# Degree-normalised adjacency product with residual add and layer normalisation

A Trainium2 kernel in raw Bass, and a series of changes to it. Each change is traced through the code, then its result is given.

The kernel walks 32 tiles of 128 output rows; SP, helped by ACT for tile 0, loads each adjacency tile in four row quarters into a two-slot buffer, with column groups of 1024 on the partition quadrants. ACT sums the signs of each quarter and scales it by the square root of the positive count, DVE adds the mask and transposes 32 by 32 blocks into `incT`, and PE multiplies by x into one PSUM bank per slot. Tiles 0 and 1 use fp32 products only; from tile 2 on most blocks are split into a rounded high part, made by ACT and Pool, and a low remainder made by Pool. DVE divides by the degree, adds the residual row and normalises, with Pool supplying the powers. Counting semaphores, with targets computed from the tile number, order all engines and every reuse of a slot.

## The reference

~~~python
import numpy as np
import jax
import jax.numpy as jnp
def _softmax(x, axis=-1):
    return jax.nn.softmax(x, axis=axis)
def _gelu(x):
    return jax.nn.gelu(x, approximate=True)
def _silu(x):
    return jax.nn.silu(x)
def _sigmoid(x):
    return jax.nn.sigmoid(x)
def _layernorm(x, axis=-1, eps=1e-05):
    m = jnp.mean(x, axis=axis, keepdims=True)
    v = jnp.var(x, axis=axis, keepdims=True)
    return (x - m) / jnp.sqrt(v + eps)
def _scatter_add(tgt, idx, src, axis=0):
    return tgt.at[idx].add(src)
def _segment_sum(src, seg, n):
    return jax.ops.segment_sum(src, seg, n)
kernel_name = 'mk_adj_resnorm_d1_adj_r2_c579a3'
def setup_inputs(seed: int=0):
    np.random.seed(seed)
    _w = jnp.asarray
    def _rec_inputs():
        import jax
        import jax.numpy as jnp
        _gk = jax.random.key(seed)
        x = -0.0002928 + 1 * jax.random.normal(jax.random.fold_in(_gk, 1), (4096, 256), jnp.float32)
        _a = jax.random.bernoulli(jax.random.fold_in(_gk, 2), 0.00195312, (4096, 4096))
        _a = jnp.logical_or(_a, jnp.swapaxes(_a, -1, -2))
        _a = jnp.logical_or(_a, jnp.eye(4096, dtype=bool))
        _af = _a.astype(jnp.float32)
        _af = _af * jax.random.uniform(jax.random.fold_in(_gk, 3), (4096, 4096), jnp.float32, 0.05, 5.41998)
        adj = _af
        return (x, adj)
    x, adj = _rec_inputs()
    def _L0_gnn_setup():
        import jax, jax.numpy as jnp
        import numpy as np
        N = 4096
        D = 256
        EPS = 1e-12
        key = jax.random.key(seed)
        k1, k2 = jax.random.split(key)
        cur = jax.random.normal(k1, (N, D), dtype=jnp.float32)
        incidence_m = jax.random.normal(k2, (N, N), dtype=jnp.float32)
        return {'cur': cur, 'incidence_m': incidence_m}
    _L0_gnn_all = _L0_gnn_setup()
    _L0_gnn_in = {k: v for k, v in _L0_gnn_all.items() if k in ()}
    del _L0_gnn_all
    return {'x': x, 'adj': adj}
def reference(x, adj):
    import jax
    import jax.numpy as jnp
    def _L0_gnn_ref(cur, incidence_m):
        import jax, jax.numpy as jnp
        import numpy as np
        N = 4096
        D = 256
        EPS = 1e-12
        mask = incidence_m > 0
        head = jax.lax.stop_gradient(mask.astype(incidence_m.dtype))
        head = head / jnp.maximum(jnp.sqrt(jnp.sum(head * head, axis=-1, keepdims=True)), EPS)
        inc = incidence_m + head
        edge_fea = inc @ cur
        edge_degree = jnp.sum(inc, axis=-1, keepdims=True)
        return edge_fea / edge_degree
    x = _layernorm(x + _L0_gnn_ref(x, adj), axis=-1)
    return x
_drawn_inputs = setup_inputs
def setup_inputs(seed=0):
    import zlib
    import numpy as np
    out = dict(_drawn_inputs(seed))
    spreads = {}
    factors = {}
    for name, (base, spread) in spreads.items():
        noise = np.random.default_rng([zlib.crc32(name.encode()), seed]).standard_normal(out[name].shape)
        drawn = base * np.exp(spread * noise) if base else spread * noise
        out[name] = jnp.asarray(drawn.astype(out[name].dtype))
    for name, factor in factors.items():
        out[name] = (out[name] * factor).astype(out[name].dtype)
    return out
~~~

## The kernel

This version passes the check below.

~~~python
import concourse.bass as bass
from concourse import mybir
from contextlib import ExitStack
def gnn_resnorm_kernel(nc: bass.Bass, x: bass.AP, adj: bass.AP, out: bass.AP):
    fp32 = mybir.dt.float32
    fp32r = mybir.dt.float32r
    bf16 = mybir.dt.bfloat16
    ALU = mybir.AluOpType
    ACT = mybir.ActivationFunctionType
    P = 128
    N, D = x.shape
    TILES = N // P
    SQ = 32
    G = P // SQ
    COLS = N // G
    B = COLS // SQ
    NATIVE = 4
    SPLIT = B - NATIVE
    EPS = 1e-5
    SIGN_SCALE = 2.0 ** 60
    SIGN_BIAS = -2.0 ** -90
    FOUR_DMAS = 16 * G
    PORT_ORDER = [0, 2, 1, 3]
    adj_v = adj.rearrange("(t q r) (g c) -> t g r q c", q=G, r=SQ, g=G)
    x_v = x.rearrange("(g b j) d -> g j b d", g=G, j=SQ)
    x_rows = x.rearrange("(t p) d -> t p d", p=P)
    out_rows = out.rearrange("(t p) d -> t p d", p=P)
    ctx = ExitStack()
    with ctx:
        def sb(name, shape, dt):
            return ctx.enter_context(nc.sbuf_tensor(name, shape, dt))
        def pb(name, shape, dt):
            return ctx.enter_context(nc.psum_tensor(name, shape, dt))
        def sem(name):
            return ctx.enter_context(nc.semaphore(name))
        raw = sb("raw", [P, 2, G, COLS], fp32)
        inc = sb("inc", [P, G, COLS], fp32)
        incT = sb("incT", [P, 2, B, G, SQ], fp32)
        x_split = sb("x_split", [P, SPLIT, 2, D], fp32r)
        x_native = sb("x_native", [P, NATIVE, D], fp32)
        inc_split0 = sb("inc_split0", [P, 2, SPLIT, G, SQ], fp32r)
        with nc.sbuf_tensor("x_stage", [P, SPLIT, D], fp32) as x_stage:
            pass
        inc_split1 = sb("inc_split1", [P, 2, SPLIT, G, SQ], fp32r)
        inc_split = [inc_split0, inc_split1]
        rows = sb("rows", [P, 6, D], fp32)
        xres = rows[:, 0:2, :]
        y = rows[:, 2:4, :]
        result = rows[:, 4:6, :]
        sign_out = sb("sign_out", [P, COLS], bf16)
        part_sums = sb("part_sums", [P, 2, 2, G], fp32)
        count = sb("count", [P, 2, G], fp32)
        norm = sb("norm", [P, 2, G], fp32)
        half = sb("half", [P, G], fp32)
        minus_half = sb("minus_half", [P, 1], fp32)
        sign_bias = sb("sign_bias", [P, 1], fp32)
        table_load = sb("table_load", [P, 1], fp32)
        quad_sum = sb("quad_sum", [P, P], fp32)
        own_quarter = sb("own_quarter", [P, G], fp32)
        deg_pick = sb("deg_pick", [P, G], fp32)
        deg = sb("deg", [P, 1], fp32)
        rdeg = sb("rdeg", [P, 1], fp32)
        stats = sb("stats", [P, 6], fp32)
        stats_seen = sb("stats_seen", [P, 1], fp32)
        mean_var = sb("mean_var", [P, 2, 2], fp32)
        var_eps = sb("var_eps", [P, 2], fp32)
        rstd = sb("rstd", [P, 2], fp32)
        scaled = [pb(f"scaled{i}", [P, COLS], fp32) for i in range(2)]
        edge = [pb(f"edge{i}", [P, 512], fp32) for i in range(2)]
        sums = [pb(f"sums{i}", [P, 512], fp32) for i in range(2)]
        first_sums = [sums[0], sums[1], edge[0], edge[1]]
        raw_in = [[sem(f"raw_in{s}{k}") for k in range(G)] for s in range(2)]
        x_in = [sem(f"x_in{i}") for i in range(4)]
        x_native_in = sem("x_native_in")
        x_hi_by_act = sem("x_hi_by_act")
        x_lo_by_pool = sem("x_lo_by_pool")
        x_lo_by_dve = sem("x_lo_by_dve")
        xres_in = [sem(f"xres_in{s}") for s in range(2)]
        consts_ready = sem("consts_ready")
        const_step = sem("const_step")
        signs_ready = sem("signs_ready")
        first_summed = sem("first_summed")
        first_count = sem("first_count")
        first_norm = sem("first_norm")
        summed = sem("summed")
        count_ready = sem("count_ready")
        norm_ready = sem("norm_ready")
        scaled_ready = sem("scaled_ready")
        inc_ready = sem("inc_ready")
        incT_ready = sem("incT_ready")
        hi_by_act = sem("hi_by_act")
        hi_by_pool = sem("hi_by_pool")
        lo_by_pool = sem("lo_by_pool")
        native_done = sem("native_done")
        hi_used = sem("hi_used")
        edge_ready = sem("edge_ready")
        dve_step = sem("dve_step")
        y_ready = sem("y_ready")
        var_ready = sem("var_ready")
        rstd_ready = sem("rstd_ready")
        result_ready = sem("result_ready")
        stored = [sem(f"stored{s}") for s in range(2)]
        block = ctx.enter_context(nc.Block())
        PAIRS = TILES // 2
        FIRST_SPLIT = 2
        X_AT = [0, 7, 14, 21, SPLIT]
        X_LO_POOL = [0, 1]
        X_LO_DVE = [2, 3]
        ACT_HI = [0, 2, 3]
        POOL_HI = [1]
        def x_part(c, h):
            return x_split[:, X_AT[c]:X_AT[c + 1], h, :]
        def x_staged(c):
            return x_stage[:, X_AT[c]:X_AT[c + 1], :]
        def hi_of(s, q):
            return inc_split[s][:, 0, :, q, :]
        def lo_of(s, q):
            return inc_split[s][:, 1, :, q, :]
        def steps_to(t):
            return 5 * t - FIRST_SPLIT if t >= FIRST_SPLIT else 4 * t
        def load_piece(eng, t, s, k, g):
            eng.dma_start(raw[SQ * g:SQ * (g + 1), s, k, :], adj_v[t, g, :, k, :]).then_inc(raw_in[s][k], 16)
        @block.sync
        def _(sp):
            def load_quarter(t, s, k, reuse):
                if reuse:
                    sp.wait_ge(inc_ready, G * t - 2 * G + k + 1)
                for g in PORT_ORDER:
                    load_piece(sp, t, s, k, g)
            def load_residual(t, s, reuse):
                if reuse:
                    sp.wait_ge(y_ready, t - 1)
                sp.dma_start(xres[:, s, :], x_rows[t]).then_inc(xres_in[s], 16)
            def store(t, s):
                sp.wait_ge(result_ready, t + 1)
                sp.dma_start(out_rows[t], result[:, s, :]).then_inc(stored[s], 16)
            for k in range(G):
                for g in (0, 1):
                    load_piece(sp, 0, 0, k, g)
            for g in PORT_ORDER:
                sp.dma_start(x_native[SQ * g:SQ * (g + 1), :, :], x_v[g, :, SPLIT:B, :]).then_inc(x_native_in, 16)
            for k in range(G):
                load_quarter(1, 1, k, False)
            for c in range(4):
                for g in PORT_ORDER:
                    sp.dma_start(x_stage[SQ * g:SQ * (g + 1), X_AT[c]:X_AT[c + 1], :],
                                 x_v[g, :, X_AT[c]:X_AT[c + 1], :]).then_inc(x_in[c], 16)
            for s in range(2):
                load_residual(s, s, False)
            for s in range(2):
                for k in range(G):
                    load_quarter(2 + s, s, k, True)
            with sp.Fori(2, PAIRS) as u:
                for s in range(2):
                    t = 2 * u + s
                    for k in range(G):
                        load_quarter(t, s, k, True)
                    store(t - 4, s)
                    load_residual(t - 2, s, True)
            for s in range(2):
                store(TILES - 4 + s, s)
                load_residual(TILES - 2 + s, s, True)
            for s in range(2):
                store(TILES - 2 + s, s)
            for s in range(2):
                sp.wait_ge(stored[s], 16 * PAIRS)
        @block.scalar
        def _(act):
            def sign_quarter(t, s, u, q, first=False, reuse=True):
                act.wait_ge(raw_in[s][q], (u + 1) * FOUR_DMAS)
                if not first:
                    act.wait_ge(signs_ready, G * t + q)
                if q == 0 and reuse:
                    act.wait_ge(summed, t - 2)
                nc.scalar.activation(sign_out[:, :], raw[:, s, q, :], ACT.Sign, scale=SIGN_SCALE,
                                     bias=SIGN_BIAS, accum_out=part_sums[:, s, 1, q:q + 1]).then_inc(signs_ready, 1)
            def scale_quarter(t, s, q, first=False):
                if first:
                    act.wait_ge(first_norm, q + 1)
                elif q == 0:
                    act.wait_ge(norm_ready, t)
                if not first or q >= 2:
                    act.wait_ge(inc_ready, G * t + q - 1)
                nc.scalar.mul(scaled[q % 2][:, :], raw[:, s, q, :], norm[:, s, q:q + 1]).then_inc(scaled_ready, 1)
            def round_quarter(t, s, q, reuse=True, staged=False):
                if reuse and not staged:
                    act.wait_ge(hi_used, t - 1 - FIRST_SPLIT)
                if staged:
                    act.wait_ge(edge_ready, t - 1)
                    act.wait_ge(x_lo_by_pool, len(X_LO_POOL))
                    act.wait_ge(x_lo_by_dve, len(X_LO_DVE))
                act.wait_ge(incT_ready, G * t + q + 1)
                nc.scalar.copy(hi_of(s, q), incT[:, s, 0:SPLIT, q, :]).then_inc(hi_by_act, 1)
            def split_x_hi(c):
                act.wait_ge(x_in[c], FOUR_DMAS)
                nc.scalar.copy(x_part(c, 0), x_staged(c)).then_inc(x_hi_by_act, 1)
            def tile(t, s, u, signs1=True, signs2=True, reuse=True, staged=False):
                scale_quarter(t, s, 2)
                if signs1:
                    sign_quarter(t + 1, 1 - s, u + s, 2)
                    sign_quarter(t + 1, 1 - s, u + s, 3)
                round_quarter(t, s, 0, reuse, staged)
                scale_quarter(t, s, 3)
                if signs2:
                    sign_quarter(t + 2, s, u + 1, 0)
                if signs1:
                    scale_quarter(t + 1, 1 - s, 0)
                round_quarter(t, s, 2, reuse, staged)
                if signs2:
                    sign_quarter(t + 2, s, u + 1, 1)
                if signs1:
                    scale_quarter(t + 1, 1 - s, 1)
                round_quarter(t, s, 3, reuse, staged)
            for k in range(G):
                for g in (2, 3):
                    load_piece(act, 0, 0, k, g)
            act.wait_ge(consts_ready, 1)
            nc.scalar.activation(table_load[:, :], sign_bias[:, :], ACT.Sign)
            sign_quarter(0, 0, 0, 0, first=True, reuse=False)
            sign_quarter(0, 0, 0, 1, reuse=False)
            scale_quarter(0, 0, 0, first=True)
            sign_quarter(0, 0, 0, 2, reuse=False)
            scale_quarter(0, 0, 1, first=True)
            sign_quarter(0, 0, 0, 3, reuse=False)
            scale_quarter(0, 0, 2, first=True)
            scale_quarter(0, 0, 3, first=True)
            for q in range(G):
                sign_quarter(1, 1, 0, q, reuse=False)
            for q in range(G):
                scale_quarter(1, 1, q)
            for c in range(4):
                split_x_hi(c)
            for q in range(G):
                sign_quarter(2, 0, 1, q, reuse=False)
            scale_quarter(2, 0, 0)
            scale_quarter(2, 0, 1)
            sign_quarter(3, 1, 1, 0)
            sign_quarter(3, 1, 1, 1)
            tile(2, 0, 1, reuse=False)
            tile(3, 1, 1, staged=True)
            with act.Fori(2, PAIRS - 1) as u:
                tile(2 * u, 0, u)
                tile(2 * u + 1, 1, u)
            tile(TILES - 2, 0, PAIRS - 1, signs2=False)
            tile(TILES - 1, 1, PAIRS - 1, signs1=False, signs2=False)
        @block.gpsimd
        def _(pool):
            nc.gpsimd.memset(quad_sum[:, :], 0.0).then_inc(const_step, 1)
            nc.gpsimd.memset(half[:, :], 0.5)
            nc.gpsimd.memset(minus_half[:, :], -0.5)
            nc.gpsimd.memset(sign_bias[:, :], SIGN_BIAS)
            nc.gpsimd.memset(own_quarter[:, :], 0.0).then_inc(const_step, 1)
            pool.wait_ge(const_step, 2)
            for g in range(G):
                v = quad_sum[:, :].rearrange("p (g j) -> p g j", g=G)
                nc.gpsimd.affine_select(out=v, in_=v, compare_op=ALU.not_equal, fill=0.5, base=-SQ * g,
                                        pattern=[[0, G], [-1, SQ]], channel_multiplier=1).then_inc(const_step, 1)
                pool.wait_ge(const_step, 3 + g)
            for g in range(G):
                last = nc.gpsimd.memset(own_quarter[SQ * g:SQ * (g + 1), g:g + 1], 2.0)
            last.then_inc(consts_ready, 1)
            def norm_of(t, s):
                pool.wait_ge(count_ready, t)
                nc.gpsimd.tensor_tensor(norm[:, s, :], count[:, s, :], half[:, :], ALU.pow).then_inc(norm_ready, 1)
            def rstd_of(t, s):
                pool.wait_ge(var_ready, t + 1)
                nc.gpsimd.tensor_tensor(rstd[:, s:s + 1], var_eps[:, s:s + 1], minus_half[:, :],
                                        ALU.pow).then_inc(rstd_ready, 1)
            def low_quarter(t, s, q, reuse=False, behind=None):
                if reuse:
                    pool.wait_ge(edge_ready, t - 1)
                if behind is not None:
                    pool.wait_ge(incT_ready, G * t + behind + 1)
                t_split = t - FIRST_SPLIT
                if q in ACT_HI:
                    pool.wait_ge(hi_by_act, len(ACT_HI) * t_split + ACT_HI.index(q) + 1)
                else:
                    pool.wait_ge(hi_by_pool, len(POOL_HI) * t_split + POOL_HI.index(q) + 1)
                nc.gpsimd.tensor_tensor(lo_of(s, q), incT[:, s, 0:SPLIT, q, :], hi_of(s, q).bitcast(fp32),
                                        ALU.subtract).then_inc(lo_by_pool, 1)
            def round_quarter(t, s, q):
                nc.gpsimd.tensor_scalar(hi_of(s, q), incT[:, s, 0:SPLIT, q, :], 1.0, 1.0,
                                        ALU.mult, ALU.mult).then_inc(hi_by_pool, 1)
            def split_x_lo(c):
                pool.wait_ge(x_hi_by_act, c + 1)
                nc.gpsimd.tensor_tensor(x_part(c, 1), x_staged(c), x_part(c, 0).bitcast(fp32),
                                        ALU.subtract).then_inc(x_lo_by_pool, 1)
            def tile(t, s, reuse=True, staged=False, more=True):
                if more:
                    norm_of(t + 1, 1 - s)
                if staged:
                    pool.wait_ge(x_hi_by_act, len(X_AT) - 1)
                    pool.wait_ge(x_lo_by_dve, len(X_LO_DVE))
                low_quarter(t, s, 0, reuse, behind=1)
                round_quarter(t, s, 1)
                rstd_of(t - 2, s)
                low_quarter(t, s, 1)
                low_quarter(t, s, 2)
                low_quarter(t, s, 3)
            for q in range(G):
                pool.wait_ge(first_count, q + 1)
                nc.gpsimd.tensor_tensor(norm[:, 0, q:q + 1], count[:, 0, q:q + 1], half[:, 0:1],
                                        ALU.pow).then_inc(first_norm, 1)
            norm_of(1, 1)
            for c in X_LO_POOL:
                split_x_lo(c)
            norm_of(2, 0)
            tile(2, 0, reuse=False)
            tile(3, 1, staged=True)
            with pool.Fori(2, PAIRS - 1) as u:
                tile(2 * u, 0)
                tile(2 * u + 1, 1)
            tile(TILES - 2, 0)
            tile(TILES - 1, 1, more=False)
            for s in range(2):
                rstd_of(TILES - 2 + s, s)
        @block.vector
        def _(dve):
            def split_x_lo(c):
                dve.wait_ge(x_hi_by_act, c + 1)
                nc.vector.tensor_tensor(x_part(c, 1), x_staged(c), x_part(c, 0).bitcast(fp32),
                                        ALU.subtract).then_inc(x_lo_by_dve, 1)
            def first_count_of(q):
                dve.wait_ge(first_summed, q + 1)
                nc.vector.tensor_scalar(count[:, 0, q:q + 1], first_sums[q][:, 0:1], float(N // 2), 1.0,
                                        ALU.add, ALU.max).then_inc(first_count, 1)
            def count_of(t, s):
                dve.wait_ge(summed, t)
                nc.vector.tensor_scalar(count[:, s, :], sums[s][:, G:2 * G], float(N // 2), 1.0,
                                        ALU.add, ALU.max).then_inc(count_ready, 1)
            def inc_quarter(t, s, q, reuse=True, reuse_deg=True):
                if reuse:
                    dve.wait_ge(incT_ready, G * t - G + q + 1)
                if reuse_deg and q == 0:
                    dve.wait_ge(summed, t)
                dve.wait_ge(scaled_ready, G * t + q + 1)
                nc.vector.scalar_tensor_tensor(inc[:, q, :], raw[:, s, q, :], 0.0, scaled[q % 2][:, :],
                                               ALU.is_gt, ALU.add,
                                               accum_out=part_sums[:, s, 0, q:q + 1]).then_inc(inc_ready, 1)
            def transpose_quarter(t, s, q, slot_split=True, reuse_slot=True):
                if q == 0:
                    if slot_split:
                        dve.wait_ge(lo_by_pool, G * (t - FIRST_SPLIT) - G)
                    elif reuse_slot:
                        dve.wait_ge(edge_ready, t - 1)
                    if slot_split:
                        dve.wait_ge(native_done, t - 1 - FIRST_SPLIT)
                dve.wait_ge(inc_ready, G * t + q + 1)
                nc.vector.transpose(incT[:, s, :, q, :],
                                    inc[:, q, :].rearrange("p (b j) -> p b j", j=SQ)).then_inc(incT_ready, 1)
            def residual(t, s, u, native=False):
                def step(ins):
                    ins.then_inc(dve_step, 1)
                def after(k):
                    dve.wait_ge(dve_step, steps_to(t) + k - (1 if native and k > 2 else 0))
                dve.wait_ge(summed, t + 2)
                step(nc.vector.scalar_tensor_tensor(deg_pick[:, :], sums[s][:, 0:G], 1.0, own_quarter[:, :],
                                                    ALU.mult, ALU.mult, accum_out=deg[:, :]))
                yield
                after(1)
                step(nc.vector.reciprocal(rdeg[:, :], deg[:, :]))
                yield
                dve.wait_ge(edge_ready, t + 1)
                dve.wait_ge(xres_in[s], 16 * (u + 1))
                after(2)
                if native:
                    nc.vector.scalar_tensor_tensor(y[:, s, :], edge[s][:, 0:D], rdeg[:, :], xres[:, s, :],
                                                   ALU.mult, ALU.add).then_inc(y_ready, 1)
                else:
                    step(nc.vector.scalar_tensor_tensor(y[:, s, :], edge[s][:, D:2 * D], rdeg[:, :], xres[:, s, :],
                                                        ALU.mult, ALU.add))
                    yield
                    after(3)
                    nc.vector.scalar_tensor_tensor(y[:, s, :], edge[s][:, 0:D], rdeg[:, :], y[:, s, :],
                                                   ALU.mult, ALU.add).then_inc(y_ready, 1)
                yield
                dve.wait_ge(y_ready, t + 1)
                step(nc.vector.bn_stats(stats[:, :], y[:, s, :]))
                yield
                after(4)
                nc.vector.tensor_copy(stats_seen[:, :], stats[:, 0:1])
                step(nc.vector.bn_aggr(mean_var[:, s, :], stats[:, :]))
                yield
                after(5)
                nc.vector.tensor_scalar(var_eps[:, s:s + 1], mean_var[:, s, 1:2], EPS, None,
                                        ALU.add).then_inc(var_ready, 1)
                yield
            def normalise(t, s, u, reuse):
                dve.wait_ge(rstd_ready, t + 1)
                if reuse:
                    dve.wait_ge(stored[s], 16 * u)
                nc.vector.tensor_scalar(result[:, s, :], y[:, s, :], mean_var[:, s, 0:1], rstd[:, s:s + 1],
                                        ALU.subtract, ALU.mult).then_inc(result_ready, 1)
            def tile(t, s, u, native=False, slot_split=True, norm_before=True, reuse_result=True, more=True):
                steps = residual(t - 2, s, u - 1, native)
                inc_quarter(t, s, 0)
                next(steps, None)
                if norm_before:
                    normalise(t - 3, 1 - s, u - 2 + s, reuse_result)
                inc_quarter(t, s, 1)
                next(steps, None)
                transpose_quarter(t, s, 0, slot_split)
                next(steps, None)
                inc_quarter(t, s, 2)
                next(steps, None)
                if more:
                    count_of(t + 1, 1 - s)
                transpose_quarter(t, s, 1, slot_split)
                next(steps, None)
                inc_quarter(t, s, 3)
                next(steps, None)
                transpose_quarter(t, s, 2, slot_split)
                next(steps, None)
                transpose_quarter(t, s, 3, slot_split)
            first_count_of(0)
            first_count_of(1)
            inc_quarter(0, 0, 0, False, False)
            first_count_of(2)
            transpose_quarter(0, 0, 0, False, False)
            inc_quarter(0, 0, 1, False, False)
            first_count_of(3)
            transpose_quarter(0, 0, 1, False, False)
            inc_quarter(0, 0, 2, False, False)
            transpose_quarter(0, 0, 2, False, False)
            inc_quarter(0, 0, 3, False, False)
            transpose_quarter(0, 0, 3, False, False)
            count_of(1, 1)
            for q in range(G):
                inc_quarter(1, 1, q, True, False)
                transpose_quarter(1, 1, q, False, False)
            for c in X_LO_DVE:
                split_x_lo(c)
            count_of(2, 0)
            tile(2, 0, 1, native=True, slot_split=False, norm_before=False)
            tile(3, 1, 1, native=True, slot_split=False, reuse_result=False)
            tile(4, 0, 2, reuse_result=False)
            tile(5, 1, 2)
            with dve.Fori(3, PAIRS - 1) as u:
                tile(2 * u, 0, u)
                tile(2 * u + 1, 1, u)
            tile(TILES - 2, 0, PAIRS - 1)
            tile(TILES - 1, 1, PAIRS - 1, more=False)
            normalise(TILES - 3, 1, PAIRS - 2, True)
            for s in range(2):
                for _ in residual(TILES - 2 + s, s, PAIRS - 1):
                    pass
                normalise(TILES - 2 + s, s, PAIRS - 1, True)
        @block.tensor
        def _(pe):
            def sum_first(q):
                pe.wait_ge(signs_ready, q + 1)
                nc.tensor.matmul(first_sums[q][:, 0:1], quad_sum[:, :], part_sums[:, 0, 1, q:q + 1],
                                 start=True, stop=True).then_inc(first_summed, 1)
            def sum_signs(t, s):
                pe.wait_ge(signs_ready, G * t + G)
                nc.tensor.matmul(sums[s][:, G:2 * G], quad_sum[:, :], part_sums[:, s, 1, :],
                                 start=True, stop=True).then_inc(summed, 1)
            def sum_quadrants(t, s, reuse=True, signs=True, first=False):
                pe.wait_ge(incT_ready, G * t + G)
                if signs:
                    pe.wait_ge(signs_ready, G * t + 3 * G)
                if first:
                    pe.wait_ge(first_count, G)
                else:
                    pe.wait_ge(count_ready, t)
                if reuse:
                    pe.wait_ge(dve_step, steps_to(t - 2) + 1)
                nc.tensor.matmul(sums[s][:, 0:2 * G], quad_sum[:, :],
                                 part_sums[:, s, :, :].rearrange("p k q -> p (k q)"),
                                 start=True, stop=True).then_inc(summed, 1)
            def native_matmul(s, b, x_of_b, start, stop):
                return nc.tensor.matmul(edge[s][:, 0:D], incT[:, s, b, :, :].rearrange("p q j -> p (q j)"), x_of_b,
                                        start=start, stop=stop)
            def native_tile(t, s, middle):
                pe.wait_ge(incT_ready, G * t + G)
                if t == 0:
                    pe.wait_ge(x_native_in, FOUR_DMAS)
                for n in range(NATIVE):
                    if n in middle:
                        middle[n]()
                    native_matmul(s, SPLIT + n, x_native[:, n, :], n == 0, False)
                for b in range(SPLIT):
                    if t == 0 and b in X_AT:
                        pe.wait_ge(x_in[X_AT.index(b)], FOUR_DMAS)
                    if NATIVE + b in middle:
                        middle[NATIVE + b]()
                    last = native_matmul(s, b, x_stage[:, b, :], False, b == SPLIT - 1)
                return last
            def native_products(t, s, signs):
                pe.wait_ge(incT_ready, G * t + G)
                pe.wait_ge(y_ready, t - 1)
                for n in range(NATIVE):
                    last = native_matmul(s, SPLIT + n, x_native[:, n, :], n == 0, False)
                    if n == SUMS_AT:
                        sum_quadrants(t, s, signs=signs)
                last.then_inc(native_done, 1)
            def split_products(t, s, first):
                t_split = t - FIRST_SPLIT
                pe.wait_ge(hi_by_act, len(ACT_HI) * (t_split + 1))
                pe.wait_ge(hi_by_pool, len(POOL_HI) * (t_split + 1))
                if first:
                    pe.wait_ge(x_lo_by_pool, len(X_LO_POOL))
                    pe.wait_ge(x_lo_by_dve, len(X_LO_DVE))
                for b in range(SPLIT):
                    for c0, c1 in ((0, D), (D, 2 * D)) if b == 0 else ((0, 2 * D),):
                        last = nc.tensor.matmul(edge[s][:, c0:c1], inc_split[s][:, 0, b, :, :].rearrange("p q j -> p (q j)"),
                                                x_split[:, b, :, :].rearrange("p h d -> p (h d)")[:, c0:c1],
                                                start=False, stop=False)
                last.then_inc(hi_used, 1)
                pe.wait_ge(lo_by_pool, G * t_split + G)
                for b in range(SPLIT):
                    last = nc.tensor.matmul(edge[s][:, D:2 * D], inc_split[s][:, 1, b, :, :].rearrange("p q j -> p (q j)"),
                                            x_split[:, b, 0, :], start=False, stop=(b == SPLIT - 1))
                last.then_inc(edge_ready, 1)
            SUMS_AT = 3
            def tile(t, s, signs=True, first=False):
                native_products(t, s, signs)
                split_products(t, s, first)
            pe.wait_ge(consts_ready, 1)
            for q in range(G):
                sum_first(q)
            native_tile(0, 0, {3: lambda: sum_signs(1, 1)}).then_inc(edge_ready, 1)
            native_tile(1, 1, {12: lambda: sum_quadrants(0, 0, reuse=False, first=True),
                               26: lambda: sum_quadrants(1, 1, reuse=False)}).then_inc(edge_ready, 1)
            tile(2, 0, first=True)
            tile(3, 1)
            with pe.Fori(2, PAIRS - 1) as u:
                for s in range(2):
                    tile(2 * u + s, s)
            tile(TILES - 2, 0, signs=False)
            tile(TILES - 1, 1, signs=False)
_INS = ["x", "adj"]
def kernel(**inputs):
    import numpy as _np
    import concourse.bacc as _bacc
    from concourse import mybir as _mybir
    from concourse.bass_utils import run_bass_kernel_spmd as _run
    nc = _bacc.Bacc("TRN2", target_bir_lowering=False, num_devices=1)
    arrays, args = {}, []
    for name in _INS:
        a = _np.ascontiguousarray(inputs[name])
        arrays[f"in_{name}_dram"] = a
        args.append(nc.dram_tensor(f"in_{name}_dram", a.shape, _mybir.dt.from_np(a.dtype), kind="ExternalInput").ap())
    shape = inputs["x"].shape
    args.append(nc.dram_tensor("out_0_dram", shape, _mybir.dt.float32, kind="ExternalOutput").ap())
    gnn_resnorm_kernel(nc, *args)
    r = _run(nc, [arrays], core_ids=[0])
    return r.results[0]["out_0_dram"]
~~~

## The check

Each version is built for the chip and then run in the instruction-level simulator with its race detector on. The run must end, and the outputs must be finite and agree with the reference within bounds. A version can fail by a data race (a PSUM bank conflict among them), a semaphore race, a deadlock, NaN or inf, wrong values, a read of memory that it has not written, or a refusal by the build. The simulator fills memory that was never written with NaN and refuses most reads of bytes that still belong to an earlier tile.

## Change 1, to the kernel above

~~~diff
--- before.py
+++ after.py
@@ -14,7 +14,7 @@
     G = P // SQ
     COLS = N // G
     B = COLS // SQ
-    NATIVE = 4
+    NATIVE = 6
     SPLIT = B - NATIVE
     EPS = 1e-5
     SIGN_SCALE = 2.0 ** 60
@@ -43,10 +43,11 @@
             pass
         inc_split1 = sb("inc_split1", [P, 2, SPLIT, G, SQ], fp32r)
         inc_split = [inc_split0, inc_split1]
-        rows = sb("rows", [P, 6, D], fp32)
+        rows = sb("rows", [P, 7, D], fp32)
         xres = rows[:, 0:2, :]
-        y = rows[:, 2:4, :]
-        result = rows[:, 4:6, :]
+        y_main = rows[:, 2, :]
+        y = rows[:, 3:5, :]
+        result = rows[:, 5:7, :]
         sign_out = sb("sign_out", [P, COLS], bf16)
         part_sums = sb("part_sums", [P, 2, 2, G], fp32)
         count = sb("count", [P, 2, G], fp32)
@@ -103,11 +104,11 @@
         block = ctx.enter_context(nc.Block())
         PAIRS = TILES // 2
         FIRST_SPLIT = 2
-        X_AT = [0, 7, 14, 21, SPLIT]
+        X_AT = [0, 7, 14, 20, SPLIT]
         X_LO_POOL = [0, 1]
         X_LO_DVE = [2, 3]
-        ACT_HI = [0, 2, 3]
-        POOL_HI = [1]
+        ACT_HI = [0, 3]
+        POOL_HI = [1, 2]
         def x_part(c, h):
             return x_split[:, X_AT[c]:X_AT[c + 1], h, :]
         def x_staged(c):
@@ -173,7 +174,7 @@
                 if q == 0 and reuse:
                     act.wait_ge(summed, t - 2)
                 nc.scalar.activation(sign_out[:, :], raw[:, s, q, :], ACT.Sign, scale=SIGN_SCALE,
-                                     bias=SIGN_BIAS, accum_out=part_sums[:, s, 1, q:q + 1]).then_inc(signs_ready, 1)
+                                     bias=sign_bias[:, 0:1], accum_out=part_sums[:, s, 1, q:q + 1]).then_inc(signs_ready, 1)
             def scale_quarter(t, s, q, first=False):
                 if first:
                     act.wait_ge(first_norm, q + 1)
@@ -205,7 +206,6 @@
                     sign_quarter(t + 2, s, u + 1, 0)
                 if signs1:
                     scale_quarter(t + 1, 1 - s, 0)
-                round_quarter(t, s, 2, reuse, staged)
                 if signs2:
                     sign_quarter(t + 2, s, u + 1, 1)
                 if signs1:
@@ -294,7 +294,8 @@
                 low_quarter(t, s, 0, reuse, behind=1)
                 round_quarter(t, s, 1)
                 rstd_of(t - 2, s)
-                low_quarter(t, s, 1)
+                low_quarter(t, s, 1, behind=2)
+                round_quarter(t, s, 2)
                 low_quarter(t, s, 2)
                 low_quarter(t, s, 3)
             for q in range(G):
@@ -367,11 +368,11 @@
                     nc.vector.scalar_tensor_tensor(y[:, s, :], edge[s][:, 0:D], rdeg[:, :], xres[:, s, :],
                                                    ALU.mult, ALU.add).then_inc(y_ready, 1)
                 else:
-                    step(nc.vector.scalar_tensor_tensor(y[:, s, :], edge[s][:, D:2 * D], rdeg[:, :], xres[:, s, :],
+                    step(nc.vector.scalar_tensor_tensor(y_main[:, :], edge[s][:, D:2 * D], rdeg[:, :], xres[:, s, :],
                                                         ALU.mult, ALU.add))
                     yield
                     after(3)
-                    nc.vector.scalar_tensor_tensor(y[:, s, :], edge[s][:, 0:D], rdeg[:, :], y[:, s, :],
+                    nc.vector.scalar_tensor_tensor(y[:, s, :], edge[s][:, 0:D], rdeg[:, :], y_main[:, :],
                                                    ALU.mult, ALU.add).then_inc(y_ready, 1)
                 yield
                 dve.wait_ge(y_ready, t + 1)
~~~

The change raises NATIVE to six, moves rounding of quarter 2 from ACT to Pool, reads the Sign bias from sign_bias, and gives the first residual sum its own y_main row. Two things are to be checked: whether every wait on hi_by_act and hi_by_pool matches the increments made per tile, and whether Pool's round_quarter of quarter 2 is ordered after its incT transpose and the slot's last readers.

ACT's `tile` keeps `round_quarter(t, s, 0, reuse, staged)` and `round_quarter(t, s, 3, reuse, staged)`, so hi_by_act rises by 2 per tile. Pool's `tile` calls `round_quarter(t, s, 1)` and `round_quarter(t, s, 2)`, so hi_by_pool also rises by 2. `low_quarter` asks for 2*t_split + 1 for quarters 0 and 1, and 2*t_split + 2 for quarters 3 and 2; `split_products` asks for 2*(t_split + 1) of each. Each Pool round stands ahead of the low quarter that waits for it, so counts and waits agree.

`low_quarter(t, s, 1, behind=2)` waits for incT_ready at 4t + 3. DVE transposes quarters in order with four increments a tile, so that count is quarter 2's transpose, and Pool's round of quarter 2 is queued behind the wait.

Earlier, quarter 0's `pool.wait_ge(edge_ready, t - 1)` shows that PE has finished tile t - 2, the last user of the slot. Tile 2 is the first user of inc_split0. Tile 3 also waits for the x_stage splits, whose bytes inc_split1 reuses.

Verdict: it passes the check.

Result: the version passed the check.

## Change 2, on top of change 1

~~~diff
--- before.py
+++ after.py
@@ -93,7 +93,6 @@
         hi_by_pool = sem("hi_by_pool")
         lo_by_pool = sem("lo_by_pool")
         native_done = sem("native_done")
-        hi_used = sem("hi_used")
         edge_ready = sem("edge_ready")
         dve_step = sem("dve_step")
         y_ready = sem("y_ready")
@@ -184,10 +183,9 @@
                     act.wait_ge(inc_ready, G * t + q - 1)
                 nc.scalar.mul(scaled[q % 2][:, :], raw[:, s, q, :], norm[:, s, q:q + 1]).then_inc(scaled_ready, 1)
             def round_quarter(t, s, q, reuse=True, staged=False):
-                if reuse and not staged:
-                    act.wait_ge(hi_used, t - 1 - FIRST_SPLIT)
+                if reuse:
+                    act.wait_ge(edge_ready, t - 1)
                 if staged:
-                    act.wait_ge(edge_ready, t - 1)
                     act.wait_ge(x_lo_by_pool, len(X_LO_POOL))
                     act.wait_ge(x_lo_by_dve, len(X_LO_DVE))
                 act.wait_ge(incT_ready, G * t + q + 1)
@@ -410,9 +408,9 @@
                 next(steps, None)
                 inc_quarter(t, s, 3)
                 next(steps, None)
-                transpose_quarter(t, s, 2, slot_split)
-                next(steps, None)
-                transpose_quarter(t, s, 3, slot_split)
+                transpose_quarter(t, s, 2)
+                next(steps, None)
+                transpose_quarter(t, s, 3)
             first_count_of(0)
             first_count_of(1)
             inc_quarter(0, 0, 0, False, False)
@@ -496,20 +494,15 @@
                         sum_quadrants(t, s, signs=signs)
                 last.then_inc(native_done, 1)
             def split_products(t, s, first):
-                t_split = t - FIRST_SPLIT
-                pe.wait_ge(hi_by_act, len(ACT_HI) * (t_split + 1))
-                pe.wait_ge(hi_by_pool, len(POOL_HI) * (t_split + 1))
+                pe.wait_ge(lo_by_pool, G * (t - FIRST_SPLIT) + G)
                 if first:
                     pe.wait_ge(x_lo_by_pool, len(X_LO_POOL))
                     pe.wait_ge(x_lo_by_dve, len(X_LO_DVE))
                 for b in range(SPLIT):
                     for c0, c1 in ((0, D), (D, 2 * D)) if b == 0 else ((0, 2 * D),):
-                        last = nc.tensor.matmul(edge[s][:, c0:c1], inc_split[s][:, 0, b, :, :].rearrange("p q j -> p (q j)"),
-                                                x_split[:, b, :, :].rearrange("p h d -> p (h d)")[:, c0:c1],
-                                                start=False, stop=False)
-                last.then_inc(hi_used, 1)
-                pe.wait_ge(lo_by_pool, G * t_split + G)
-                for b in range(SPLIT):
+                        nc.tensor.matmul(edge[s][:, c0:c1], inc_split[s][:, 0, b, :, :].rearrange("p q j -> p (q j)"),
+                                         x_split[:, b, :, :].rearrange("p h d -> p (h d)")[:, c0:c1],
+                                         start=False, stop=False)
                     last = nc.tensor.matmul(edge[s][:, D:2 * D], inc_split[s][:, 1, b, :, :].rearrange("p q j -> p (q j)"),
                                             x_split[:, b, 0, :], start=False, stop=(b == SPLIT - 1))
                 last.then_inc(edge_ready, 1)
~~~

The change removes hi_used, makes ACT's round_quarter wait on edge_ready, and has split_products wait once on lo_by_pool and interleave high and low matmuls per block. Two things are to be checked: whether edge_ready at t - 1 covers the last reads of the inc_split slot without a circular wait, and whether lo_by_pool at its full count implies that all high quarters of the tile are written.

edge_ready gains one increment per tile, from the native tiles 0 and 1 and then from the last low matmul of `split_products`. Matmuls complete in program order, so t - 1 increments mean that tiles 0 to t - 2 have made all their reads. Tile t - 2 is the previous user of `inc_split[s]`. For tile 3 the count 2 covers the native reads of x_stage, and the staged waits cover its splits.

To finish tile t - 2, PE needs its high and low quarters (from tile 2 on) and, in `sum_quadrants`, signs_ready at 4(t - 2) + 12 = 4t + 4. ACT signs the last quarters of tile t inside tile t - 1, ahead of that tile's first round. DVE's residual inside tile t - 2 asks for no more of edge_ready than t - 3. Each requirement lies ahead of ACT's wait, so no circle closes.

Pool adds four to lo_by_pool per tile. Quarters 0 and 3 each wait for their hi_by_act count, quarters 1 and 2 for their hi_by_pool count. The full count 4(t - 2) + 4 therefore follows all four high writes.

Verdict: it passes the check.

Result: the version passed the check.

## Change 3, on top of change 2

~~~diff
--- before.py
+++ after.py
@@ -22,7 +22,7 @@
     FOUR_DMAS = 16 * G
     PORT_ORDER = [0, 2, 1, 3]
     adj_v = adj.rearrange("(t q r) (g c) -> t g r q c", q=G, r=SQ, g=G)
-    x_v = x.rearrange("(g b j) d -> g j b d", g=G, j=SQ)
+    x_v = x.rearrange("(g j b) d -> g j b d", g=G, j=SQ)
     x_rows = x.rearrange("(t p) d -> t p d", p=P)
     out_rows = out.rearrange("(t p) d -> t p d", p=P)
     ctx = ExitStack()
@@ -408,9 +408,9 @@
                 next(steps, None)
                 inc_quarter(t, s, 3)
                 next(steps, None)
-                transpose_quarter(t, s, 2)
-                next(steps, None)
-                transpose_quarter(t, s, 3)
+                transpose_quarter(t, s, 2, slot_split)
+                next(steps, None)
+                transpose_quarter(t, s, 3, slot_split)
             first_count_of(0)
             first_count_of(1)
             inc_quarter(0, 0, 0, False, False)
~~~

The change reorders the x_v view from "(g b j) d" to "(g j b) d" and passes slot_split to the last two transpose_quarter calls. Two things are to be checked: whether transpose_quarter reads slot_split only for quarter 0, and whether each partition and block of x_stage and x_native holds the x row whose adj column sits at that partition and block of incT.

`transpose_quarter` tests slot_split only under `if q == 0:`. The two edited calls pass q as 2 and 3, so they issue the same wait on inc_ready and the same transpose. That edit leaves the waits and the data unchanged.

`adj_v` puts column 1024g + c on partition group g. The transpose reads `inc[:, q, :].rearrange("p (b j) -> p b j", j=SQ)`, so c = 32b + j, and DVE transposes each 32 by 32 block within its partition group. Partition 32g + j, block b of incT therefore holds adj column 1024g + 32b + j.

With "(g j b) d", `x_v[g, j, b]` is x row 1024g + 32j + b, and the loads put that row in partition 32g + j, block b of x_stage and x_native. In group 0, block 1, partition 0, adj column 32 meets x row 1. The two indices agree only where b equals j, 32 of the 1024 pairs of a group. Shapes, waits and the degree sums stay valid, so PE sums finite products of neighbours' weights with other nodes' features.

Verdict: it gives wrong values.

Result: the version gave wrong values.

~~~text
output 0 (4096, 256): relative error 3.593e-01 (under 2e-2 is asked for); farthest at (3834, 6): -2.364999294281006 for -0.40936821699142456
~~~

## Change 4, to the kernel above

~~~diff
--- before.py
+++ after.py
@@ -173,7 +173,7 @@
                 if q == 0 and reuse:
                     act.wait_ge(summed, t - 2)
                 nc.scalar.activation(sign_out[:, :], raw[:, s, q, :], ACT.Sign, scale=SIGN_SCALE,
-                                     bias=SIGN_BIAS, accum_out=part_sums[:, s, 1, q:q + 1]).then_inc(signs_ready, 1)
+                                     bias=sign_bias[:, 0:1], accum_out=part_sums[:, s, 1, q:q + 1]).then_inc(signs_ready, 1)
             def scale_quarter(t, s, q, first=False):
                 if first:
                     act.wait_ge(first_norm, q + 1)
~~~

The change replaces the immediate SIGN_BIAS in sign_quarter's activation with the per-partition operand sign_bias[:, 0:1]. Two things are to be checked: whether Pool's memset of sign_bias is ordered before ACT's first Sign activation through consts_ready, and whether sign_bias holds SIGN_BIAS on all 128 partitions, unchanged, for every later sign_quarter.

Pool issues `nc.gpsimd.memset(sign_bias[:, :], SIGN_BIAS)` before the full memset of own_quarter, whose increment is the second of const_step. Pool waits for `const_step` 2, runs four affine_selects, and the last memset of own_quarter raises consts_ready. The Trainium skill, "GPSIMD Engine Reference", states that an instruction completes only when all eight cores have signalled. Each core takes its instructions in FIFO order, so the own_quarter completion follows every core's share of sign_bias. ACT's `act.wait_ge(consts_ready, 1)` stands before the table_load activation and before the first `sign_quarter`, so the operand is written before it is read.

sign_bias is [P, 1] in fp32, and the memset covers all 128 partitions. The value -2^-90 is a normal fp32 number, so no precision is lost against the immediate. That memset is its one write; table_load and every `sign_quarter` take it as an input. ACTIVATE adds a [P, 1] pointer bias in the same fused multiply-add, so a zero still gives -1 and an entry of 0.05 or more gives +1. The counts and their square roots are unchanged.

Verdict: it passes the check.

Result: the version passed the check.

## Change 5, on top of change 4

~~~diff
--- before.py
+++ after.py
@@ -103,11 +103,11 @@
         block = ctx.enter_context(nc.Block())
         PAIRS = TILES // 2
         FIRST_SPLIT = 2
-        X_AT = [0, 7, 14, 21, SPLIT]
+        X_AT = [0, 7, 14, 20, SPLIT]
         X_LO_POOL = [0, 1]
         X_LO_DVE = [2, 3]
-        ACT_HI = [0, 2, 3]
-        POOL_HI = [1]
+        ACT_HI = [0, 3]
+        POOL_HI = [1, 2]
         def x_part(c, h):
             return x_split[:, X_AT[c]:X_AT[c + 1], h, :]
         def x_staged(c):
~~~

The change moves the third X_AT boundary from 21 to 20 and lists quarter 2 under POOL_HI instead of ACT_HI. Two things are to be checked: whether the round_quarter calls on ACT and Pool raise hi_by_act and hi_by_pool by exactly the lengths of ACT_HI and POOL_HI per tile, and whether the X_AT chunks still cover every block of x_stage and x_split once.

ACT's `tile` still rounds quarters 0, 2 and 3, so hi_by_act rises by 3 per tile. Pool's `tile` still makes the single call `round_quarter(t, s, 1)`, so hi_by_pool rises by 1 per tile, while POOL_HI now has two entries.

In Pool's first split tile t_split is 0. Quarter 0 waits for hi_by_act 1, the round of quarter 1 brings hi_by_pool to 1, and `low_quarter(t, s, 1)` needs exactly 1. `low_quarter(t, s, 2)` then finds 2 in POOL_HI at index 1 and waits for hi_by_pool 0 + 1 + 1 = 2. The next increment comes from the round in tile 3, queued behind this wait on Pool itself. PE's `split_products` also asks for hi_by_pool 2, so edge_ready stays at 2, and the other engines run dry behind Pool and PE. Quarter 3's hi_by_act target, 2, is a second fault, since the rounds of quarters 0 and 2 already satisfy it; that wait sits behind the stuck one.

The X_AT chunks hold 7, 7, 6 and 8 blocks, 28 in all, each covered once. Pool waits for its own later instruction.

Verdict: it deadlocks.

Result: the version deadlocked.

~~~text
DeadlockException: Deadlock detected!
simulate(): machine quiescent with 11 timeline(s) still parked — deadlock:
  Core 0: PL waits for an instruction of its own.
  The program has branches, so an instruction said to be still to come may never run.
  Core 0: PL is stuck at I-751 (TensorTensor, kernel.py:279): hi_by_pool (Sem131) is 1 and must be >= 2. PL I-762 (TensorScalarPtr, kernel.py:282) would add 1, but comes 6 instructions after this wait, on the same engine; 4 more instructions would add to it.
  Core 0: DVE is stuck at I-1007 (TensorScalarPtr, kernel.py:337): scaled_ready (Sem127) is 16 and must be >= 17. ACT I-518 (Activation, kernel.py:184) would add 1, but comes 1 instruction after I-517, where ACT is stuck; 15 more instructions would add to it.
[cut]
~~~

## Change 6, on top of change 2

~~~diff
--- before.py
+++ after.py
@@ -48,7 +48,7 @@
         y_main = rows[:, 2, :]
         y = rows[:, 3:5, :]
         result = rows[:, 5:7, :]
-        sign_out = sb("sign_out", [P, COLS], bf16)
+        sign_out = pb("sign_out", [P, COLS], mybir.dt.int32)
         part_sums = sb("part_sums", [P, 2, 2, G], fp32)
         count = sb("count", [P, 2, G], fp32)
         norm = sb("norm", [P, 2, G], fp32)
@@ -408,9 +408,9 @@
                 next(steps, None)
                 inc_quarter(t, s, 3)
                 next(steps, None)
-                transpose_quarter(t, s, 2)
-                next(steps, None)
-                transpose_quarter(t, s, 3)
+                transpose_quarter(t, s, 2, slot_split)
+                next(steps, None)
+                transpose_quarter(t, s, 3, slot_split)
             first_count_of(0)
             first_count_of(1)
             inc_quarter(0, 0, 0, False, False)
~~~

The change allocates sign_out in PSUM as int32 instead of in SBUF as bf16, and passes slot_split to the last two transpose_quarter calls. Two things are to be checked: whether sign_out, scaled, edge and sums together fit in the eight PSUM banks of a partition, and whether ACT's writes to sign_out stay clear of any bank that another engine accesses.

A PSUM partition holds 8 banks of 2 KiB. `scaled` is two tensors of COLS = 1024 fp32 values, 4096 bytes or 2 banks each, which makes 4 banks. `edge` and `sums` are two tensors each of 512 fp32 values, 1 bank apiece, which makes another 4. In the version it starts from these six tensors fill all 8 banks. The new `sign_out = pb("sign_out", [P, COLS], mybir.dt.int32)` needs 4096 bytes, 2 more banks, for 10 in all.

The allocations are made in code order, and all of them stay open on `ctx`. sign_out stands first and takes 2 banks, the two scaled tensors bring the total to 6, and the two edge tensors bring it to 8. The list that creates `sums` comes next, and its first tensor finds no bank left.

sign_out would occupy two whole banks, written by ACT alone with a 4-byte dtype, as the Trainium skill, "PSUM — Partial Sum Buffer", requires of PSUM writes. Bank sharing decides nothing here, because allocation stops before any engine instruction is issued.

Verdict: the build refuses it.

Result: the version was refused by the build.

~~~text
AssertionError: ran out of PSUM while allocating tensor sums0 (dt.float32[128, 512])
  line 540, in kernel: gnn_resnorm_kernel(nc, *args)
  line 71, in gnn_resnorm_kernel: sums = [pb(f"sums{i}", [P, 512], fp32) for i in range(2)]
  line 33, in pb: return ctx.enter_context(nc.psum_tensor(name, shape, dt))
~~~

## Change 7, on top of change 2

~~~diff
--- before.py
+++ after.py
@@ -366,7 +366,7 @@
                     nc.vector.scalar_tensor_tensor(y[:, s, :], edge[s][:, 0:D], rdeg[:, :], xres[:, s, :],
                                                    ALU.mult, ALU.add).then_inc(y_ready, 1)
                 else:
-                    step(nc.vector.scalar_tensor_tensor(y_main[:, :], edge[s][:, D:2 * D], rdeg[:, :], xres[:, s, :],
+                    step(nc.vector.scalar_tensor_tensor(y[:, s, :], edge[s][:, D:2 * D], rdeg[:, :], xres[:, s, :],
                                                         ALU.mult, ALU.add))
                     yield
                     after(3)
@@ -408,9 +408,9 @@
                 next(steps, None)
                 inc_quarter(t, s, 3)
                 next(steps, None)
-                transpose_quarter(t, s, 2)
-                next(steps, None)
-                transpose_quarter(t, s, 3)
+                transpose_quarter(t, s, 2, slot_split)
+                next(steps, None)
+                transpose_quarter(t, s, 3, slot_split)
             first_count_of(0)
             first_count_of(1)
             inc_quarter(0, 0, 0, False, False)
~~~

The change sends the first residual product to y[:, s, :] instead of y_main, leaves the second product's operands as they are, and passes slot_split to the last two transpose_quarter calls. Two things are to be checked: whether the earlier write to y[:, s, :] follows the last read of the slot's previous tile, and whether y_main holds this tile's first product when the second instruction reads it.

`residual` for tiles 0 to 29 runs inside DVE's `tile` two tiles later. The previous tile in `y[:, s, :]` is read last by its `normalise`, which DVE issues one `tile` call before that one; tiles 30 and 31 are finished after the last `tile` call, also behind that `normalise`. The new first write also stands behind `after(2)`, which waits for a reciprocal queued after that normalise in DVE's FIFO. The earlier write to y therefore follows the last read of the slot.

`y_main` is `rows[:, 2, :]`. The loads write rows 0 and 1 through xres, the products write rows 3 and 4 through y, and normalise writes rows 5 and 6 through result. The first product was y_main's writer, and its destination is now `y[:, s, :]`. The second product still adds `y_main[:, :]`.

Tiles 0 and 1 take the `native` branch, which adds xres directly. The first residual outside that branch, tile 2's, finishes its first product in y, passes `after(3)`, and then reads 256 values per partition of rows that were never written. The sum would take those unwritten values and overwrite the first product held in y.

Verdict: it reads memory that it has not written, or goes out of bounds.

Result: the version read memory that it had not written, or went out of bounds.

~~~text
RuntimeError: Attempt to read data for sbuf tensor rows (id: 14) accessed memory that's uninitialized
~~~
